# A change to a kernel

A Trainium2 kernel in raw Bass. Each change is traced through the code before it is run; then its result is given, and at the end why.

## The inputs

The reference program's inputs, by name, type and shape:

~~~text
x: float32 [8, 512, 256]
ctx_1024: float32 [8, 512, 256]
L0_xattn_Wq: float32 [256, 256]
L0_xattn_bq: float32 [256]
L0_xattn_Wk: float32 [256, 256]
L0_xattn_bk: float32 [256]
L0_xattn_Wv: float32 [256, 256]
L0_xattn_bv: float32 [256]
L0_xattn_Wo: float32 [256, 256]
L0_xattn_bo: float32 [256]
L0_ffn_W1: float32 [8, 1024, 256]
L0_ffn_b1: float32 [8, 1024]
L0_ffn_W2: float32 [8, 256, 1024]
L0_ffn_b2: float32 [8, 256]
~~~

## The kernel

This version passes the check below. Parts that the changes do not touch are left out, as marked.

~~~python
from contextlib import ExitStack
import concourse.bass as bass
from concourse import mybir
F32 = mybir.dt.float32
F32R = mybir.dt.float32r
ALU = mybir.AluOpType
ACT = mybir.ActivationFunctionType
AX = mybir.AxisListType
P = 128
B = 8
S = 512
D = 256
H = 16
HD = D // H
INTER = 1024
C = S // P
F = D // P
OC = INTER // P
QUADS = H // 4
UNITS = QUADS * 16
LEAD = 28
# ... lines 22 to 25 left out
HALF = 64
KN, KS = HALF - 1, HALF
PAIRS = H // 2
NATS = 3
# ... lines 30 to 46 stand in the diff
LAST_YT_BANKS = (4, 5)
LAST_Z_BANKS = (0, 3, 7, 2)
def xattn_ffn(nc, x, ctxT, wqT, bq, wkT, bk, wvT, bv, woT, bo, w1, b1, w2T, b2, out):
    with ExitStack() as stack:
        def sb(name, shape, dt=F32):
            return stack.enter_context(nc.sbuf_tensor(name, shape, dt))
        def pb(name):
            return stack.enter_context(nc.psum_tensor(name, [P, S], F32))
        def sem(name):
            return stack.enter_context(nc.semaphore(name))
        ident = sb("ident", [P, P])
# ... lines 58 to 62 left out
        w_hi = sb("w_hi", [P, 4, F, D], F32R)
        w_lo = sb("w_lo", [P, 4, F, D], F32R)
# ... lines 65 to 69 left out
        ctx_hi = sb("ctx_hi", [P, F, S], F32R)
        ctx_lo = sb("ctx_lo", [P, F, S], F32R)
        ctx_in = sb("ctx_in", [P, F, S])
        normed = sb("normed", [P, C, D])
        normedT_hi = sb("normedT_hi", [P, F, S], F32R)
        normedT_lo = sb("normedT_lo", [P, F, S], F32R)
# ... lines 76 to 78 left out
        rstd = [sb(f"rstd{i}", [P, C]) for i in range(2)]
        shift = [sb(f"shift{i}", [P, C]) for i in range(2)]
        hi = sb("hi", [P, 2, 2, S], F32R)
        lo = sb("lo", [P, 2, 2, S], F32R)
        qs = sb("qs", [P, PAIRS, S], F32R)
# ... lines 84 to 90 stand in the diff
        even_sum = sb("even_sum", [P, S])
        pair_ctx = sb("pair_ctx", [P, S])
        odd_sum = sb("odd_sum", [P, S])
        sums = sb("sums", [P, 32])
        inv_small = sb("inv_small", [P, 32])
        inv_sum = sb("inv_sum", [P, S])
        attnT_hi = sb("attnT_hi", [P, 2, S], F32R)
        attnT_lo = sb("attnT_lo", [P, 2, S], F32R)
        y = sb("y", [P, C, D])
        w1_in = sb("w1_in", [P, OC, D])
        w2_in = sb("w2_in", [P, OC, D])
        b1_in = sb("b1_in", [P, OC])
# ... lines 103 to 109 stand in the diff
        w_in = probs[0][:, :, :].rearrange("p w (f d) -> p w f d", f=F)
        st_bank = [pb("st0"), pb("st1")]
        nat_bank = [pb(f"nat{i}") for i in range(NATS)]
        pv_bank = pb("pv")
        misc = [pb("misc0"), pb("misc1")]
# ... lines 115 to 119 left out
        ffn_loaded = sem("ffn_loaded")
# ... lines 121 to 130 left out
        act_set = sem("act_set")
        st_done = sem("st_done")
# ... lines 133 to 140 stand in the diff
        yT_done = sem("yT_done")
        z_done = sem("z_done")
        w21_done = sem("w21_done")
        exp_done = sem("exp_done")
        xT_ready = sem("xT_ready")
        yT_ready = sem("yT_ready")
# ... lines 147 to 151 left out
        w21_hi_ready = sem("w21_hi_ready")
        w_hi_ready = sem("w_hi_ready")
        w_ready = sem("w_ready")
        even_out = sem("even_out")
# ... lines 156 to 166 stand in the diff
        y_ready = sem("y_ready")
        out_ready = sem("out_ready")
# ... lines 169 to 172 left out
        norm_ready = [sem("xnorm_ready"), sem("ynorm_ready")]
        v_stacked = sem("v_stacked")
        attn_ready = sem("attn_ready")
        ctx_ready = sem("ctx_ready")
# ... lines 177 to 188 left out
        last_wo = sem("last_wo")
        last_y = sem("last_y")
# ... lines 191 to 199 stand in the diff
            if not post and FIRST_LEAD + 2 * u < u + LEAD:
                return [(b, FIRST_LEAD + 2 * u + i) for i in range(2)]
            n = u + LEAD
# ... lines 203 to 208 stand in the diff
            if not (isinstance(value, int) and value <= 0):
                eng.wait_ge(s, value)
        def wait_apart(eng, s, value):
            wait(eng, s, value)
            if not isinstance(value, int):
                eng.sem_inc(passed[eng.engine], 1)
# ... lines 215 to 223 left out
        def _(sp):
            def load_x(b):
                sp.dma_start(x_in[:, :, :], x[b].rearrange("(p c) d -> p c d", c=C)).then_inc(x_loaded, 16)
# ... lines 227 to 236 left out
            def stack_quad(b, g):
                wait_apart(sp, st_done, UNITS * (b - 1) + 16 * g + 16)
                rows = slice(64 * (g % 2), 64 * (g % 2) + 64)
                for which, dst in ((1, ks), (0, qs)):
                    wait_apart(sp, lo_ready, 4 * b + QK_ORDER.index((which, g // 2)) + 1)
                    for s, halves in enumerate(SLOTS):
                        src = (hi, lo)[halves[which]]
# ... lines 244 to 250 stand in the diff
                             max_hi[:, :].bitcast(F32)).then_inc(max_rows, 16)
            def store_out(b, half):
                wait_apart(sp, out_ready, 2 * b + half + 1)
                sp.dma_start(out[b].rearrange("(p c) d -> p c d", c=C)[:, 2 * half:2 * half + 2, :],
                             y[:, 2 * half:2 * half + 2, :]).then_inc(stored, 16)
            def gather_sums(b, pair):
                n = 2 * b + pair
                wait_apart(sp, even_out, n + 1)
                wait_apart(sp, odd_copied, n + 1)
                wait_apart(sp, recip_ready, n)
                sp.dma_start(sums[0:64, :], even_sum[16:P:32, :]).then_inc(sums_in, 16)
                sp.dma_start(sums[64:P, :], odd_sum[0:P:32, :]).then_inc(sums_in, 16)
# ... lines 263 to 269 left out
            def spread_inverse(b, pair):
                n = 2 * b + pair
                wait_apart(sp, inv_saved, 32 * n + 32)
                wait_apart(sp, attn_ready, n)
                sp.dma_start(inv_sum[:, :],
                             inv_dram.rearrange("j t s -> (j t) s").unsqueeze(1).to_broadcast([8, HD, S]))\
# ... lines 276 to 284 stand in the diff
                    wait_apart(sp, w21_done, 2 * b)
                    wait_apart(sp, b2_part_ready, b)
                    load_ffn(b)
# ... lines 288 to 312 stand in the diff
            load_x(0)
            load_ctx(0)
            load_w(WK, wkT, const_qk)
            sp.dma_start(bqk[:, 1, :], bk).then_inc(const_qk, 16)
            load_w(WQ, wqT, const_qk)
# ... lines 318 to 341 left out
        def _(pe):
            mm = nc.tensor.matmul
            def stay_warm(n, bank):
                for _ in range(n):
                    mm(misc[bank][:, 0:P], ones[:, :], ident[:, :], start=True, stop=True)
            def nat(b, n):
                g, c, (jj, jp) = n // 16, n % 16 // 4, NAT_HEADS[n % 4]
# ... lines 349 to 357 stand in the diff
                if u % 16 == 0:
                    wait(pe, max_rows, 16 * (4 * b + g + 1))
                wait(pe, exp_done, UNITS * b + u - (2 if not prep and u >= LAST_ST + 2 else 1))
                mm(st_of(u, prep)[:, :], ks[rows, 2 * g + jj, kc * P:(kc + 1) * P], qs[rows, 2 * g + jj, :],
                   start=True, stop=True).then_inc(st_done, 1)
            def pv(b, n):
# ... lines 364 to 372 left out
                for j in range(4):
                    last = mm(pv_bank[32 * j:32 * j + 32, :], vs[:, kc, 4 * g + j, :],
                              probs[n % 2][:, j, :], start=(kc == 0), stop=(kc == 3),
                              tile_position=(0, 32 * j), skip_group_check=True)
                last.then_inc(pv_done, 1)
            def product(dst, left, right, start=True, stop=True):
                for n, (i, j) in enumerate(((0, 0), (1, 0), (0, 1))):
                    last = mm(dst, left[i], right[j], start=start and n == 0, stop=stop and n == 2)
                return last
# ... lines 382 to 402 stand in the diff
                last = product(misc[bank][:, :], halves((w_hi, w_lo), ALL, w, f, slice(m * P, (m + 1) * P)),
# ... lines 404 to 412 stand in the diff
                                   halves((w_hi, w_lo), ALL, WV, f, ALL), start=(f == 0), stop=(f == F - 1))
                if c % 2:
                    last.then_inc(v_done, 1)
# ... lines 416 to 535 stand in the diff
                            pv(b - 1, 15)
                    jobs(b, u, post, prep)
# ... lines 538 to 540 left out
            pe.wait_ge(ctx_ready, 1)
# ... lines 542 to 550 left out
            for i in (2, 3):
                for f in range(F):
                    qk(0, i, FIRST_BANKS[i], f)
            pe.wait_ge(w_ready, 3)
            for c in range(C):
                v(0, c, 6 + c // 2)
            pe.wait_ge(lo_ready, 4)
# ... lines 558 to 568 stand in the diff
            pv(LAST, 15)
            pe.wait_ge(last_comb, 1)
            pe.wait_ge(exp_done, UNITS * B)
            for c in range(C):
                last = mm(misc[LAST_SUMS_BANK][:, 8 * c:8 * c + 8], odd_sum[:, c * P:(c + 1) * P],
# ... lines 574 to 588 stand in the diff
            for c in range(C):
                wo_part(misc[LAST_WO_BANKS[c]][:, 0:D], c, 1).then_inc(last_wo, 1)
            pe.wait_ge(b2_part_ready, B)
            pe.wait_ge(w21_ready, B)
# ... lines 593 to 608 left out
        def _(act):
# ... lines 610 to 615 left out
            def xT_copy(b, f, bank):
                wait(act, xT_done, 2 * b + f + 1)
                wait(act, z_done, 2 * (b - 2))
                wait(act, qk_done, 4 * b)
                act.activation(normedT_hi[:, f, :], misc[bank][:, :], ACT.Copy).then_inc(xT_hi, 1)
            def yT_copy(b, f, bank, prep):
                wait(act, yT_done, 2 * b + f + 1)
                wait(act, qk_done, 4 * (b + 2) if prep else 0)
                wait(act, z_done, 2 * b)
                act.activation(normedT_hi[:, f, :], misc[bank][:, :], ACT.Copy).then_inc(yT_hi, 1)
# ... lines 626 to 643 left out
            def odd_quad(b, pair):
                n = 2 * b + pair
                wait(act, pv_done, 16 * b + 8 * pair + 8)
                wait(act, sums_in, 32 * n)
                act.activation(odd_sum[:, :], pv_bank[:, :], ACT.Copy).then_inc(odd_copied, 1)
            def normalise(which, b, src, c0, c1):
                wait(act, rstd_ready[which], b + 1)
                for c in range(c0, c1):
                    act.activation(normed[:, c, :], src[:, c, :], ACT.Identity, bias=shift[which][:, c:c + 1],
                                   scale=rstd[which][:, c:c + 1]).then_inc(norm_ready[which], 1)
            def b2_copy(b):
# ... lines 655 to 670 stand in the diff
                wait(act, qk_done, 4 * b)
                act.activation(ctx_hi[:, :, :], ctx_in[:, :, :], ACT.Copy).then_inc(ctx_hi_ready, 1)
            def attn_split(b, pair):
                n = 2 * b + pair
                wait(act, divided, n + 1)
                wait(act, wo_done, 2 * b)
                act.activation(attnT_hi[:, pair, :], pair_ctx[:, :], ACT.Copy).then_inc(attn_hi_ready, 1)
            def turn(b, post, prep, load):
# ... lines 679 to 685 stand in the diff
                    if prep:
                        if u == 6:
                            wait(act, xT_done, 2 * (b + 1))
# ... lines 689 to 727 stand in the diff
            act.wait_ge(dve_set, 1)
            act.wait_ge(const_qk, CONSTS_QK)
            act.activation(w_hi[:, WK], w_in[:, WK], ACT.Copy).then_inc(w_hi_ready, 1)
            ctx_split(0)
            act.activation(w_hi[:, WQ], w_in[:, WQ], ACT.Copy, scale=SCALE).then_inc(w_hi_ready, 1)
            act.activation(bqk[:, 0, :], bq_in[:, :], ACT.Copy, scale=SCALE).then_inc(act_set, 1)
# ... lines 734 to 737 left out
            xT_copy(0, 1, 3)
            hi_half(0, 1, FIRST_BANKS[1])
            act.wait_ge(const_in, CONSTS)
            act.activation(w_hi[:, WV], w_in[:, WV], ACT.Copy).then_inc(w_hi_ready, 1)
# ... lines 742 to 748 stand in the diff
            ctx_split(1)
            turns(act, turn)
            w21_copy(LAST)
            attn_split(LAST, 1)
            act.wait_ge(yT_done, 2 * LAST)
# ... lines 754 to 757 left out
        def _(dve):
            def row_max(b, n):
                g = n // 16
                wait(dve, nat_done, UNITS * b + n + 1)
# ... lines 762 to 774 stand in the diff
                    dve.bn_stats(stats[which][:, c, :], src[:, c, :]).then_inc(stat_done[which], 1)
            def aggregate(which, b):
                wait(dve, stat_done[which], 4 * b + 4)
                wait_apart(dve, norm_ready[which], 4 * b)
                for c in range(C):
                    dve.bn_aggr(mean_var[which][:, c, :], stats[which][:, c, :]).then_inc(aggr_done[which], 1)
            def lo_half(b, i, bank):
                which, m = QK_ORDER[i]
# ... lines 783 to 786 left out
            def rest(dst, src, hi_part, done):
                dve.tensor_tensor(dst, src, hi_part.bitcast(F32), ALU.subtract).then_inc(done, 1)
            def xT_rest(b, f, bank):
                wait(dve, xT_hi, 2 * b + f + 1)
                wait(dve, qk_done, 4 * b)
                wait(dve, z_done, 2 * (b - 2))
                rest(normedT_lo[:, f, :], misc[bank][:, :], normedT_hi[:, f, :], xT_ready)
            def yT_rest(b, f, bank, prep):
                wait(dve, yT_hi, 2 * b + f + 1)
                wait(dve, qk_done, 4 * (b + 2) if prep else 0)
                wait(dve, z_done, 2 * b)
                rest(normedT_lo[:, f, :], misc[bank][:, :], normedT_hi[:, f, :], yT_ready)
# ... lines 799 to 806 stand in the diff
                                         w_hi[:, w].bitcast(F32), ALU.mult, ALU.subtract).then_inc(w_ready, 1)
            def v_copy(b, half, bank):
                wait(dve, v_done, 2 * b + half + 1)
                wait(dve, v_stacked, 4 * b)
                dve.tensor_tensor(v_nat[:, 2 * half:2 * half + 2, :],
                                  misc[bank][:, :].rearrange("p (c d) -> p c d", c=2), bv_all[:, :, :].to_broadcast([P, 2, D]),
                                  ALU.add).then_inc(v_ready, 1)
            def odd_quad(b, pair):
                n = 2 * b + pair
                wait(dve, odd_copied, n + 1)
                wait(dve, even_masked, n + 1)
                wait(dve, attn_ready, n)
                dve.scalar_tensor_tensor(pair_ctx[:, :], pv_bank[:, :], half_hi[:, 0:1], even_ctx[:, :],
                                         ALU.mult, ALU.add).then_inc(odd_out, 1)
# ... lines 821 to 825 left out
            def y_half(b, half, bank):
# ... lines 827 to 833 left out
            def out_half(b, half, bank):
                wait(dve, z_done, 2 * b + half + 1)
                wait(dve, yb_ready, b + 1)
                dve.tensor_tensor(y[:, 2 * half:2 * half + 2, :],
                                  misc[bank][:, :].rearrange("p (c d) -> p c d", c=2),
# ... lines 839 to 844 stand in the diff
                    if u >= 56 and load:
                        u0, row = 56, b + 2
                    if u0 is not None:
                        if u == u0:
                            wait(dve, x_loaded, 16 * (row + 1))
                        if u in (u0, u0 + 1):
                            c = 2 * (u - u0)
# ... lines 852 to 896 stand in the diff
            dve.tensor_reduce(half_lo[:, :], halves[:, 0], AX.XY, ALU.add).then_inc(dve_set, 1)
            dve.tensor_reduce(half_hi[:, :], halves[:, 1], AX.XY, ALU.add).then_inc(dve_set, 1)
# ... lines 899 to 912 left out
            w_rest(WV)
            lo_half(0, 2, FIRST_BANKS[2])
            w_rest(WO)
            lo_half(0, 3, FIRST_BANKS[3])
# ... lines 917 to 925 stand in the diff
            dve.scalar_tensor_tensor(odd_sum[:, :], pv_bank[:, :], half_lo[:, 0:1], odd_sum[:, :],
                                     ALU.mult, ALU.add).then_inc(last_comb, 1)
            dve.wait_ge(even_masked, 2 * B)
            dve.wait_ge(attn_ready, 2 * LAST + 1)
# ... lines 930 to 967 left out
        def _(pool):
# ... lines 969 to 989 left out
            def divide(b, pair):
                n = 2 * b + pair
                wait(pool, inv_ready, 16 * n + 16)
                wait(pool, odd_out, n + 1)
                pool.tensor_tensor(pair_ctx[:, :], pair_ctx[:, :], inv_sum[:, :], ALU.mult).then_inc(divided, 1)
# ... lines 995 to 1034 left out
            def turn(b, post, prep, load):
                if not post:
                    inverse_root(0, b + 1)
# ... lines 1038 to 1055 stand in the diff
                if load:
                    inverse_root(0, b + 2)
                add_bo(b)
            pool.memset(ident[:, :], 0.0).then_inc(pool_set, 1)
# ... lines 1060 to 1109 left out
~~~

## The check

Each version is built for the chip and then run in the instruction-level simulator with its race detector on. The run must end, and the outputs must be finite and agree with the reference within bounds. A version can fail by a data race, a semaphore race, a deadlock, NaN or inf, wrong values, a read of memory that it has not written, or a refusal by the build. The simulator fills memory that was never written with NaN and refuses most reads of bytes that still belong to an earlier tile.

## Change 1, to the kernel above

~~~diff
--- before.py
+++ after.py
@@ -30,17 +30,26 @@
 LAST = B - 1
 B2_STEPS = 11
 WQ, WK, WV, WO = range(4)
-ATTN_SPLIT = 59
+ATTN_SPLIT = 58
 ST_HEADS = ((0, 0), (0, 1), (1, 0), (1, 1))
 NAT_HEADS = ((0, 1), (0, 0), (1, 1), (1, 0))
 STACKS = 2 * len(SLOTS) * 16
 QK_ORDER = ((1, 0), (1, 1), (0, 0), (0, 1))
-QK_UNITS = (8, 9, 15, 16, 17, 19, 20, 21)
 QK_BANKS = (0, 1, 0, 1)
 FIRST_BANKS = (0, 1, 4, 5)
-W21_UNITS = ((29, 31, 32, 33, 34, 35, 36, 37), (51, 53, 55, 57, 59, 60, 61, 63))
+RING = UNITS + QUADS
+STEPS = ((0, 0), (0, 1), (1, 0), (1, 1))
+K_UNITS = (4, 5, 7, 8)
+XT_UNITS = (12, 13)
+Q_UNITS = (16, 17, 19, 20)
+B2_UNIT = 22
+WO_UNITS = (24, 25, 27, 28)
+V_UNITS = (32, 33, 35, 36)
+YT_UNITS = (39, 40)
 Z_UNITS = (44, 45, 47, 48)
-HALF_UNITS = (10, 17, 20, 22)
+W21_UNITS = ({51: (0, 1), 52: (2, 3), 53: (4, 5), 55: (6, 7)},
+             {56: (0,), 57: (1, 2), 59: (3, 4), 60: (5,), 61: (6,), 63: (7,)})
+HALF_UNITS = (9, 10, 21, 22)
 LAST_ST = 42
 LAST_WO_BANKS = (4, 5, 6, 1)
 LAST_SUMS_BANK, LAST_INV_BANK = 2, 3
@@ -84,7 +93,7 @@
         ks = sb("ks", [P, PAIRS, S], F32R)
         v_nat = sb("v_nat", [P, C, D])
         vs = sb("vs", [P, C, H, 32])
-        neg_max = sb("neg_max", [P, 2, 16])
+        neg_max = sb("neg_max", [P, 2, P])
         max_hi = sb("max_hi", [16, P], F32R)
         probs = [sb(f"probs{i}", [P, 4, S]) for i in range(2)]
         even_ctx = sb("even_ctx", [P, S])
@@ -103,7 +112,6 @@
         b2_in = sb("b2_in", [1, D])
         b2_part = sb("b2_part", [P, 5, D])
         b2_all = sb("b2_all", [P, D])
-        w21_half = sb("w21_half", [P, D])
         w21_hi = sb("w21_hi", [P, F, D], F32R)
         w21_lo = sb("w21_lo", [P, F, D], F32R)
         inv_dram = nc.dram_tensor("inv_dram", (4, 2, S), F32, kind="Internal").ap()
@@ -133,8 +141,10 @@
         nat_done = sem("nat_done")
         pv_done = sem("pv_done")
         maxT_done = sem("maxT_done")
+        maxT_half = sem("maxT_half")
         xT_done = sem("xT_done")
         qk_done = sem("qk_done")
+        half_done = {job: sem(f"{job}_half_done") for job in ("k", "xT", "q", "wo", "v", "yT", "z", "w21")}
         v_done = sem("v_done")
         wo_done = sem("wo_done")
         b2_done = sem("b2_done")
@@ -156,11 +166,9 @@
         even_masked = sem("even_masked")
         odd_copied = sem("odd_copied")
         b2_ready = sem("b2_ready")
-        w21_first = sem("w21_first")
         w21_ready = sem("w21_ready")
         max_done = sem("max_done")
         lo_ready = sem("lo_ready")
-        max_ready = sem("max_ready")
         v_ready = sem("v_ready")
         odd_out = sem("odd_out")
         recip_ready = sem("recip_ready")
@@ -191,9 +199,13 @@
         last_norm = sem("last_norm")
         last_z = sem("last_z")
         passed = {e.engine: sem(f"passed_{n}") for e, n in
-                  ((nc.sync, "sp"), (nc.vector, "dve"), (nc.gpsimd, "pool"))}
-        def nat_of(n):
-            return nat_bank[n % NATS if n < UNITS - 1 else 1]
+                  ((nc.sync, "sp"), (nc.vector, "dve"), (nc.gpsimd, "pool"), (nc.tensor, "pe"))}
+        def at_nat(n):
+            return n + n // 16
+        def at_maxT(g):
+            return 17 * g + 16
+        def ring(at):
+            return nat_bank[at % NATS]
         def st_of(u, prep):
             return (st_bank + nat_bank)[u % 3] if not prep and u >= LAST_ST else st_bank[u % 2]
         def nats_of(b, u, post, prep):
@@ -203,6 +215,11 @@
             if n < UNITS:
                 return [(b, n)]
             return [(b + 1, n - UNITS)] if prep else []
+        def maxT_of(b, u, prep):
+            n = u + LEAD
+            if n % 16 or (n > UNITS and not prep):
+                return None
+            return (b, n // 16 - 1) if n <= UNITS else (b + 1, (n - UNITS) // 16 - 1)
         CONSTS_QK = 4 * 16
         CONSTS = 4 * 16
         def wait(eng, s, value):
@@ -244,7 +261,7 @@
                         sp.dma_start(dst[s:P:4, 2 * g:2 * g + 2, :].bitcast(F32),
                                      src[rows, which, g // 2, :].bitcast(F32)).then_inc(stacked[g], 16)
             def store_max(b, g):
-                wait_apart(sp, max_ready, 4 * b + g + 1)
+                wait_apart(sp, max_done, RING * b + at_maxT(g) + 1)
                 wait_apart(sp, st_done, UNITS * (b - 1) + 16 * g + 16)
                 dst = qs[KN:P:HALF, 2 * g:2 * g + 2, :].bitcast(F32)
                 sp.dma_start(dst.rearrange("a h (c t) -> a (h c) t", c=C),
@@ -276,9 +293,12 @@
                     .then_inc(inv_ready, 16)
             def turn(b, post, prep, load):
                 if post:
+                    stack_quad(b, 3)
                     gather_sums(b - 1, 1)
-                    stack_quad(b, 3)
                 store_max(b, 1)
+                if load:
+                    wait_apart(sp, norm_ready[0], 4 * (b + 2))
+                    load_x(b + 2)
                 if post:
                     save_inverse(b - 1, 1)
                     spread_inverse(b - 1, 1)
@@ -288,25 +308,23 @@
                 if prep:
                     stack_quad(b + 1, 0)
                 store_max(b, 2)
+                if prep:
+                    stack_quad(b + 1, 1)
+                gather_sums(b, 0)
                 if load:
-                    wait_apart(sp, norm_ready[0], 4 * (b + 2))
-                    load_x(b + 2)
                     wait_apart(sp, v_done, 2 * (b + 2))
                     wait_apart(sp, qk_done, 4 * (b + 2))
                     load_ctx(b + 2)
-                if prep:
-                    stack_quad(b + 1, 1)
-                gather_sums(b, 0)
                 store_max(b, 3)
                 save_inverse(b, 0)
+                spread_inverse(b, 0)
+                if prep:
+                    stack_quad(b + 1, 2)
                 if post:
                     store_out(b - 1, 0)
-                spread_inverse(b, 0)
-                if post:
                     store_out(b - 1, 1)
                 load_y(b)
                 if prep:
-                    stack_quad(b + 1, 2)
                     store_max(b + 1, 0)
             def load_w(which, src, done):
                 sp.dma_start(w_in[:, which], src.rearrange("(f p) d -> p f d", p=P)).then_inc(done, 16)
@@ -349,9 +367,16 @@
                 rows = slice(HALF * jp, HALF * jp + KN)
                 if n % 16 == 0:
                     wait(pe, stacked[g], STACKS * (b + 1))
-                wait(pe, max_done, UNITS * b + {0: -3, 1: 0, 2: -1, UNITS - 1: n - 1}.get(n, n - 2))
-                mm(nat_of(n)[:, :], qs[rows, 2 * g + jj, c * P:(c + 1) * P], ks[rows, 2 * g + jj, :],
+                at = at_nat(n)
+                wait(pe, max_done, RING * b + {0: -1, 1: 0, 2: -2}.get(at, at - 2))
+                mm(ring(at)[:, :], qs[rows, 2 * g + jj, c * P:(c + 1) * P], ks[rows, 2 * g + jj, :],
                    start=True, stop=True).then_inc(nat_done, 1)
+            def maxT(b, g, rows):
+                at = at_maxT(g)
+                wait_apart(pe, max_done, RING * b + at)
+                cols = slice(rows.start, rows.stop)
+                return nc.tensor.transpose(ring(at)[:, cols],
+                                           neg_max[rows, g % 2, :], ident[rows, cols])
             def st(b, u, prep):
                 g, kc, (jj, jp) = u // 16, u % 16 // 4, ST_HEADS[u % 4]
                 rows = slice(HALF * jp, HALF * jp + KS)
@@ -382,21 +407,29 @@
             def halves(pair, *index):
                 return [t[index] for t in pair]
             ALL = slice(None)
+            TILES = (slice(0, HALF), slice(HALF, P))
+            TERMS = ((0, 0), (1, 0), (0, 1))
+            def order(phase):
+                return (0, 1) if phase == 0 else (1, 0)
+            def crossed(job, count, phase):
+                if phase == 1:
+                    wait_apart(pe, half_done[job], count)
             def transposeT(bank, f, done):
                 for c in range(C):
                     last = nc.tensor.transpose(misc[bank][:, c * P:(c + 1) * P],
                                                normed[:, c, f * P:(f + 1) * P], ident[:, :])
                 last.then_inc(done, 1)
+            def transposed(phase, job, done):
+                for c in range(C):
+                    for t in order(phase):
+                        f, rows = t ^ phase, TILES[t]
+                        last = nc.tensor.transpose(misc[f][:, c * P + HALF * t:c * P + HALF * t + HALF],
+                                                   normed[rows, c, f * P:(f + 1) * P], ident[rows, rows])
+                        if c == C - 1:
+                            last.then_inc(done if phase else half_done[job], 1)
             def xT(b, f, bank):
                 wait(pe, norm_ready[0], 4 * b + 4)
                 transposeT(bank, f, xT_done)
-            def yT(b, f, bank):
-                wait(pe, norm_ready[1], 4 * b + 4)
-                transposeT(bank, f, yT_done)
-            def maxT(b, g, bank):
-                wait(pe, max_done, UNITS * b + 16 * g + 16)
-                nc.tensor.transpose(misc[bank][0:16, 0:P], neg_max[:, g % 2, :],
-                                    ident[:, :]).then_inc(maxT_done, 1)
             def qk(b, i, bank, f):
                 which, m = QK_ORDER[i]
                 src, w = ((normedT_hi, normedT_lo), WQ) if which == 0 else ((ctx_hi, ctx_lo), WK)
@@ -404,9 +437,31 @@
                                halves(src, ALL, f, ALL), start=(f == 0), stop=(f == F - 1))
                 if f == F - 1:
                     last.then_inc(qk_done, 1)
+            def qk_step(which, phase, f):
+                src, w = ((normedT_hi, normedT_lo), WQ) if which == 0 else ((ctx_hi, ctx_lo), WK)
+                for n, (i, j) in enumerate(TERMS):
+                    for t in order(phase):
+                        m, rows = t ^ phase, TILES[t]
+                        last = mm(misc[m][:, :], (w_hi, w_lo)[i][rows, w, f, m * P:(m + 1) * P], src[j][rows, f, :],
+                                  start=(phase == 0 and f == 0 and n == 0), stop=(phase == 1 and f == F - 1 and n == 2))
+                        if f == F - 1 and n == 2:
+                            last.then_inc(qk_done if phase else half_done["qk"[which]], 1)
+            def rows_step(job, lefts, rights, phase, s, done):
+                for f in range(F):
+                    for n, (i, j) in enumerate(TERMS):
+                        for t in order(phase):
+                            half, rows = t ^ phase, TILES[t]
+                            c = 2 * half + s
+                            last = mm(misc[half][:, s * D:(s + 1) * D], lefts[i][rows, f, c * P:(c + 1) * P],
+                                      rights[j](rows, f), start=(phase == 0 and s == 0 and f == 0 and n == 0),
+                                      stop=(phase == 1 and s == 1 and f == F - 1 and n == 2), skip_group_check=True)
+                            if s == 1 and f == F - 1 and n == 2:
+                                last.then_inc(done if phase else half_done[job], 1)
+            def weight(w):
+                return [lambda rows, f, part=part: part[rows, w, f, :] for part in (w_hi, w_lo)]
+            def merged():
+                return [lambda rows, f, part=part: part[rows, f, :] for part in (w21_hi, w21_lo)]
             def v(b, c, bank):
-                if c == 0:
-                    wait(pe, ctx_ready, b + 1)
                 for f in range(F):
                     last = product(misc[bank][:, (c % 2) * D:(c % 2 + 1) * D],
                                    halves((ctx_hi, ctx_lo), ALL, f, slice(c * P, (c + 1) * P)),
@@ -416,120 +471,105 @@
             def wo_part(dst, c, f):
                 return product(dst, halves((attnT_hi, attnT_lo), ALL, f, slice(c * P, (c + 1) * P)),
                                halves((w_hi, w_lo), ALL, WO, f, ALL), start=(f == 0), stop=(f == F - 1))
-            def wo_(b, c, bank):
-                if c == 0:
-                    wait(pe, attn_ready, 2 * b + 2)
-                for f in range(F):
-                    last = wo_part(misc[bank][:, (c % 2) * D:(c % 2 + 1) * D], c, f)
-                if c % 2:
-                    last.then_inc(wo_done, 1)
             def b2sum(b, bank):
                 wait(pe, b2_part_ready, b + 1)
                 mm(misc[bank][:, 0:D], ones[:, :], b2_part[:, 0, :], start=True, stop=True).then_inc(b2_done, 1)
             def z_part(dst, c, f, start):
                 return product(dst, halves((normedT_hi, normedT_lo), ALL, f, slice(c * P, (c + 1) * P)),
                                halves((w21_hi, w21_lo), ALL, f, ALL), start=start, stop=(f == F - 1))
-            def z(b, c, bank):
-                if c == 0:
-                    wait(pe, yT_ready, 2 * b + 2)
-                    wait(pe, w21_ready, b + 1)
-                for f in range(F):
-                    last = z_part(misc[bank][:, (c % 2) * D:(c % 2 + 1) * D], c, f, f == 0)
-                if c % 2:
-                    last.then_inc(z_done, 1)
-            def w21_part(b, n, bank):
+            def w21_part(n, bank):
                 f, o = n // OC, n % OC
-                if n == 0:
-                    wait(pe, ffn_loaded, 64 * (b + 1))
                 last = mm(misc[bank][:, 0:D], w1_in[:, o, f * P:(f + 1) * P], w2_in[:, o, :],
                           start=(o == 0), stop=(o == OC - 1))
                 if o == OC - 1:
                     last.then_inc(w21_done, 1)
+            def w21_step(phase, o):
+                for t in order(phase):
+                    f, rows = t ^ phase, TILES[t]
+                    last = mm(misc[f][:, 0:D], w1_in[rows, o, f * P:(f + 1) * P], w2_in[rows, o, :],
+                              start=(phase == 0 and o == 0), stop=(phase == 1 and o == OC - 1))
+                    if o == OC - 1:
+                        last.then_inc(w21_done if phase else half_done["w21"], 1)
             def jobs(b, u, post, prep):
-                if prep:
-                    if u == 0:
-                        wait(pe, max_ready, 4 * b + 1)
-                        wait(pe, w21_first, b + (0 if post else 1))
-                    if u in (0, 1):
-                        v(b + 1, u, 1)
-                    if u == 3:
+                if prep and u in K_UNITS:
+                    phase, f = STEPS[K_UNITS.index(u)]
+                    if u == K_UNITS[0]:
+                        wait(pe, w21_ready, b if post else 1)
+                        wait(pe, v_ready, 2 * b + 2)
+                        wait(pe, ctx_ready, b + 2)
+                    if f == 0:
+                        crossed("k", 2 * b + 2, phase)
+                    qk_step(1, phase, f)
+                if prep and u in XT_UNITS:
+                    phase = XT_UNITS.index(u)
+                    if phase == 0:
+                        wait(pe, lo_ready, 4 * b + 6)
+                        wait_apart(pe, norm_ready[0], 4 * b + 8)
+                    crossed("xT", 2 * b + 2, phase)
+                    transposed(phase, "xT", xT_done)
+                if prep and u in Q_UNITS:
+                    phase, f = STEPS[Q_UNITS.index(u)]
+                    if u == Q_UNITS[0]:
+                        wait(pe, xT_ready, 2 * b + 4)
+                    if f == 0:
+                        crossed("q", 2 * b + 2, phase)
+                    qk_step(0, phase, f)
+                if post and u in WO_UNITS:
+                    phase, half = STEPS[WO_UNITS.index(u)]
+                    if u == WO_UNITS[0]:
+                        wait(pe, b2_ready, b)
+                        wait(pe, lo_ready, 4 * b + 8 if prep else 0)
+                        wait(pe, attn_ready, 2 * b)
+                    if half == 0:
+                        crossed("wo", 2 * b, phase)
+                    rows_step("wo", (attnT_hi, attnT_lo), weight(WO), phase, half, wo_done)
+                if prep and u in V_UNITS:
+                    phase, half = STEPS[V_UNITS.index(u)]
+                    if u == V_UNITS[0]:
+                        wait(pe, y_ready, 2 * b if post else 0)
+                        wait(pe, lo_ready, 4 * b + 8)
+                    if half == 0:
+                        crossed("v", 2 * b + 2, phase)
+                    rows_step("v", (ctx_hi, ctx_lo), weight(WV), phase, half, v_done)
+                if post and u in YT_UNITS:
+                    phase = YT_UNITS.index(u)
+                    if phase == 0:
+                        wait(pe, v_ready, 2 * b + 4 if prep else 0)
+                        wait(pe, y_ready, 2 * b)
+                        wait_apart(pe, norm_ready[1], 4 * b)
+                    crossed("yT", 2 * b, phase)
+                    transposed(phase, "yT", yT_done)
+                if post and u in Z_UNITS:
+                    phase, half = STEPS[Z_UNITS.index(u)]
+                    if u == Z_UNITS[0]:
+                        wait(pe, yT_ready, 2 * b)
                         wait(pe, w21_ready, b)
-                    if u in (3, 4):
-                        v(b + 1, u - 1, 0)
-                if u == 7:
-                    wait(pe, max_ready, 4 * b + 1)
-                    wait(pe, v_ready, 2 * b + 3 if prep else 0)
-                    maxT(b, 1, 1)
-                if prep:
-                    if u == 11:
-                        wait(pe, max_ready, 4 * b + 2)
-                        xT(b + 1, 0, 1)
-                    if u == 12:
-                        wait(pe, lo_ready, 4 * b + 5)
-                        xT(b + 1, 1, 0)
-                    if u in QK_UNITS:
-                        i, f = QK_UNITS.index(u) // 2, QK_UNITS.index(u) % 2
-                        if u == QK_UNITS[0]:
-                            wait(pe, v_ready, 2 * b + 4)
-                        if i in (1, 2) and f == 0:
-                            wait(pe, xT_ready, 2 * b + 2 + i)
-                        if i == 3 and f == 0:
-                            wait(pe, lo_ready, 4 * b + 6)
-                        qk(b + 1, i, QK_BANKS[i], f)
-                if u == 23:
-                    wait(pe, lo_ready, 4 * b + 7 if prep else 0)
-                    wait(pe, w21_ready, b)
-                    maxT(b, 2, 0)
-                if post:
-                    if u == 24:
-                        wait(pe, lo_ready, 4 * b + 8 if prep else 0)
-                        wait(pe, max_ready, 4 * b + 2)
-                    if u in (24, 25):
-                        wo_(b - 1, u - 24, 1)
-                    if u == 27:
-                        wait(pe, max_ready, 4 * b + 3)
-                    if u in (27, 28):
-                        wo_(b - 1, u - 25, 0)
-                    if u == 31:
-                        wait(pe, y_ready, 2 * b)
-                        b2sum(b - 1, 0)
-                if post and u in W21_UNITS[0]:
-                    n = W21_UNITS[0].index(u)
-                    if n == 0:
-                        wait(pe, y_ready, 2 * b - 1)
-                    w21_part(b, n, 1)
-                if post:
-                    if u == 36:
-                        wait(pe, b2_ready, b)
-                        yT(b - 1, 0, 0)
-                    if u == 39:
-                        wait(pe, w21_first, b + 1)
-                        yT(b - 1, 1, 1)
-                if u == 40:
-                    wait(pe, yT_ready, 2 * b - 1 if post else 0)
-                    wait(pe, max_ready, 4 * b + 3)
-                    maxT(b, 3, 0)
-                if post and u in Z_UNITS:
-                    c = Z_UNITS.index(u)
-                    if c == 0:
-                        wait(pe, max_ready, 4 * b + 4)
-                    z(b - 1, c, c // 2)
-                if u in W21_UNITS[1]:
-                    n = W21_UNITS[1].index(u)
-                    if n == 0:
-                        wait(pe, out_ready, 2 * b - 1 if post else 0)
-                        wait(pe, max_ready, 4 * b + 4)
-                    w21_part(b, OC + n, 0)
-                if u == 54 and prep:
-                    wait(pe, out_ready, 2 * b if post else 0)
-                    wait(pe, w21_first, b + 1)
-                    maxT(b + 1, 0, 1)
+                    if half == 0:
+                        crossed("z", 2 * b, phase)
+                    rows_step("z", (normedT_hi, normedT_lo), merged(), phase, half, z_done)
+                for phase in range(2):
+                    for o in W21_UNITS[phase].get(u, ()) if post else ():
+                        if phase == 0 and o == 0:
+                            wait(pe, out_ready, 2 * b)
+                            wait(pe, ffn_loaded, 64 * (b + 1))
+                        if o == 0:
+                            crossed("w21", 2 * b, phase)
+                        w21_step(phase, o)
             def turn(b, post, prep, load):
                 for u in range(UNITS):
+                    turned = maxT_of(b, u, prep)
+                    if turned:
+                        maxT(*turned, TILES[1]).then_inc(maxT_half, 1)
                     st(b, u, prep)
                     for row, n in nats_of(b, u, post, prep):
                         nat(row, n)
+                    if turned:
+                        wait_apart(pe, maxT_half, 4 * turned[0] + turned[1])
+                        maxT(*turned, TILES[0]).then_inc(maxT_done, 1)
                     if u % 4 == 2:
+                        if post and u == B2_UNIT:
+                            wait(pe, lo_ready, 4 * b + 7 if prep else 0)
+                            b2sum(b - 1, 0)
                         if u > 4:
                             pv(b, u // 4 - 1)
                         elif post:
@@ -558,11 +598,13 @@
             pe.wait_ge(dve_set, 5)
             pe.wait_ge(v_ready, 2)
             for n in range(FIRST_LEAD):
+                if n == 16:
+                    maxT(0, 0, slice(0, P)).then_inc(maxT_done, 1)
                 nat(0, n)
-                if n < OC:
-                    w21_part(0, n, 1)
-                if n == 17:
-                    maxT(0, 0, 0)
+                if n == 0:
+                    pe.wait_ge(ffn_loaded, 64)
+                if n < F * OC:
+                    w21_part(n, n // OC)
             pe.wait_ge(rows_set, 2)
             pe.wait_ge(ones_in, 16)
             turns(pe, turn)
@@ -574,15 +616,17 @@
                           pick[:, :, :].rearrange("p j t -> p (j t)"), start=True, stop=True)
             last.then_inc(last_sums, 1)
             pe.wait_ge(attn_ready, 2 * LAST + 1)
-            pe.wait_ge(max_done, UNITS * B)
+            pe.wait_ge(max_done, RING * B)
             pe.wait_ge(out_ready, 2 * LAST)
-            for c in range(C):
+            for c in range(C - 1):
                 wo_part(misc[LAST_WO_BANKS[c]][:, 0:D], c, 0)
             pe.wait_ge(last_recip, 1)
             for c in range(C):
                 last = mm(misc[LAST_INV_BANK][:, c * P:(c + 1) * P],
                           even_sum[:, c * P:(c + 1) * P], ident[:, :], start=True, stop=True)
             last.then_inc(last_inv, 1)
+            pe.wait_ge(w21_ready, B)
+            wo_part(misc[LAST_WO_BANKS[C - 1]][:, 0:D], C - 1, 0)
             pe.wait_ge(odd_out, 2 * B)
             stay_warm(10, 7)
             pe.wait_ge(last_attn, 1)
@@ -655,16 +699,11 @@
                 wait(act, b2_done, b + 1)
                 wait(act, yb_ready, b)
                 act.activation(b2_all[:, :], misc[0][:, 0:D], ACT.Copy).then_inc(b2_ready, 1)
-            def w21_copy_first(b):
-                wait(act, w21_done, 2 * b + 1)
-                wait(act, w21_ready, b)
-                act.activation(w21_half[:, :], misc[1][:, 0:D], ACT.Copy).then_inc(w21_first, 1)
             def w21_copy(b):
                 wait(act, z_done, 2 * b)
-                wait(act, w21_first, b + 1)
-                act.activation(w21_hi[:, 0, :], w21_half[:, :], ACT.Copy).then_inc(w21_hi_ready, 1)
                 wait(act, w21_done, 2 * b + 2)
-                act.activation(w21_hi[:, 1, :], misc[0][:, 0:D], ACT.Copy).then_inc(w21_hi_ready, 1)
+                for f in range(F):
+                    act.activation(w21_hi[:, f, :], misc[f][:, 0:D], ACT.Copy).then_inc(w21_hi_ready, 1)
             def ctx_split(b):
                 wait(act, ctx_loaded, 16 * (b + 1))
                 wait(act, v_done, 2 * b)
@@ -679,7 +718,7 @@
                 for u in range(UNITS):
                     exp(b, u, prep)
                     if post:
-                        if u == 0:
+                        if u == 0 and not (isinstance(b, int) and b == 1):
                             w21_copy(b - 1)
                         if u == 3:
                             odd_quad(b - 1, 1)
@@ -689,39 +728,34 @@
                             wait(act, yT_done, 2 * (b - 1) if post else 0)
                         if u in (6, 7):
                             normalise(0, b + 1, x_in, 2 * (u - 6), 2 * (u - 6) + 2)
-                        if u in (12, 13):
-                            f = u - 12
-                            xT_copy(b + 1, f, 1 - f)
+                        if u in (14, 15):
+                            xT_copy(b + 1, u - 14, u - 14)
                         if u in HALF_UNITS:
                             i = HALF_UNITS.index(u)
                             hi_half(b + 1, i, QK_BANKS[i])
+                    if post and u == 18:
+                        attn_split(b - 1, 1)
                     if u in (19, 51):
                         even_quad(b, u // 32)
-                    if u in (22, 54):
+                    if post and u == 23:
+                        b2_copy(b - 1)
+                    if u in (24, 54):
                         mask_even(b, u // 32)
                     if not prep and u == 57:
                         wait(act, sums_in, 32 * (2 * b + 1))
                         act.activation(odd_sum[:, :], even_sum[:, :], ACT.Copy,
                                        scale=half_hi[:, 0:1]).then_inc(last_even, 1)
+                    if u == 35:
+                        odd_quad(b, 0)
                     if post:
-                        if u == 32:
-                            b2_copy(b - 1)
-                        if u == 33:
+                        if u == 36:
                             wait(act, xT_done, 2 * (b + 2) if prep else 0)
                             wait(act, yT_done, 2 * (b - 1))
-                        if u in (33, 34):
-                            normalise(1, b - 1, y, 2 * (u - 33), 2 * (u - 33) + 2)
-                        if u == 37:
-                            yT_copy(b - 1, 0, 0, prep)
-                    if u == 35:
-                        odd_quad(b, 0)
-                    if post and u == 38:
-                        w21_copy_first(b)
-                    if post and u == 40:
-                        yT_copy(b - 1, 1, 1, prep)
-                    if post and u == 21:
-                        attn_split(b - 1, 1)
-                    if load and u == 43:
+                        if u in (36, 37):
+                            normalise(1, b - 1, y, 2 * (u - 36), 2 * (u - 36) + 2)
+                        if u in (41, 42):
+                            yT_copy(b - 1, u - 41, u - 41, prep)
+                    if load and u == 50:
                         ctx_split(b + 2)
                     if u == ATTN_SPLIT:
                         attn_split(b, 0)
@@ -742,7 +776,7 @@
             hi_half(0, 2, FIRST_BANKS[2])
             act.activation(w_hi[:, WO], w_in[:, WO], ACT.Copy).then_inc(w_hi_ready, 1)
             hi_half(0, 3, FIRST_BANKS[3])
-            w21_copy_first(0)
+            w21_copy(0)
             act.wait_ge(dve_set, 4)
             act.wait_ge(w_ready, 4)
             act.wait_ge(ctx_loaded, 32)
@@ -762,13 +796,13 @@
                 if n % 16 == 0:
                     wait(dve, maxT_done, 4 * b + g - 1)
                 jj, jp = NAT_HEADS[n % 4]
-                at = 8 * jp + 4 * jj + n % 16 // 4
-                dve.tensor_reduce(neg_max[:, g % 2, at:at + 1], nat_of(n)[:, :], AX.X, ALU.max,
+                col = 8 * jp + 4 * jj + n % 16 // 4
+                dve.tensor_reduce(neg_max[:, g % 2, col:col + 1], ring(at_nat(n))[:, :], AX.X, ALU.max,
                                   negate=True).then_inc(max_done, 1)
-            def max_halves(b, g, bank):
+            def max_row(b, g):
                 wait(dve, maxT_done, 4 * b + g + 1)
                 wait(dve, max_rows, 16 * (4 * b + g))
-                dve.tensor_copy(max_hi[:, :], misc[bank][0:16, 0:P]).then_inc(max_ready, 1)
+                dve.tensor_copy(max_hi[:, :], ring(at_maxT(g))[0:16, 0:P]).then_inc(max_done, 1)
             def statistics(which, b, src, c0, c1):
                 wait(dve, aggr_done[which], 4 * b)
                 for c in range(c0, c1):
@@ -799,8 +833,8 @@
             def w21_rest(b):
                 wait(dve, w21_hi_ready, 2 * b + 2)
                 wait(dve, z_done, 2 * b)
-                dve.tensor_tensor(w21_lo[:, 0, :], w21_half[:, :], w21_hi[:, 0, :].bitcast(F32), ALU.subtract)
-                rest(w21_lo[:, 1, :], misc[0][:, 0:D], w21_hi[:, 1, :], w21_ready)
+                dve.tensor_tensor(w21_lo[:, 0, :], misc[0][:, 0:D], w21_hi[:, 0, :].bitcast(F32), ALU.subtract)
+                rest(w21_lo[:, 1, :], misc[1][:, 0:D], w21_hi[:, 1, :], w21_ready)
             def w_rest(w):
                 wait(dve, w_hi_ready, (WK, WQ, WV, WO).index(w) + 1)
                 dve.scalar_tensor_tensor(w_lo[:, w], w_in[:, w], SCALE if w == WQ else 1.0,
@@ -839,6 +873,9 @@
                                   y[:, 2 * half:2 * half + 2, :], ALU.add).then_inc(out_ready, 1)
             def turn(b, post, prep, load):
                 for u in range(UNITS):
+                    turned = maxT_of(b, u, prep)
+                    if turned:
+                        max_row(*turned)
                     for row, n in nats_of(b, u, post, prep):
                         row_max(row, n)
                     u0, row = (0, b + 1) if not post else (None, None)
@@ -852,45 +889,35 @@
                             statistics(0, row, x_in, c, c + 2)
                         if u == u0 + 2:
                             aggregate(0, row)
+                    if post and u == 1 and not (isinstance(b, int) and b == 1):
+                        w21_rest(b - 1)
                     if post:
                         if u == 3:
                             odd_quad(b - 1, 1)
                         if u == 11:
                             invert(b - 1, 1)
-                    if prep and u in (3, 5):
-                        v_copy(b + 1, (u - 3) // 2, (5 - u) // 2)
-                    if post and u == 1:
-                        w21_rest(b - 1)
-                    if u == 8:
-                        max_halves(b, 1, 1)
-                    if prep and u in (13, 14):
-                        xT_rest(b + 1, u - 13, 14 - u)
-                    if post and u in (38, 41):
-                        f = (u - 38) // 3
-                        yT_rest(b - 1, f, f, prep)
                     if prep and u in HALF_UNITS:
                         i = HALF_UNITS.index(u)
                         lo_half(b + 1, i, QK_BANKS[i])
-                    if u == 24:
-                        max_halves(b, 2, 0)
+                    if prep and u in (14, 15):
+                        xT_rest(b + 1, u - 14, u - 14)
                     if post:
-                        if u in (26, 29):
-                            half = (u - 26) // 3
-                            y_half(b - 1, half, 1 - half)
-                        if u == 30:
+                        if u in (29, 30):
+                            y_half(b - 1, u - 29, u - 29)
+                        if u == 31:
                             aggregate(1, b - 1)
                     if u == 35:
                         odd_quad(b, 0)
-                    if u == 41:
-                        max_halves(b, 3, 0)
-                    if post and u in (46, 49):
-                        half = (u - 46) // 3
-                        out_half(b - 1, half, half)
-                    if u == 44:
+                    if prep and u in (37, 38):
+                        v_copy(b + 1, u - 37, u - 37)
+                    if post and u in (42, 43):
+                        yT_rest(b - 1, u - 42, u - 42, prep)
+                    if u == 45:
                         invert(b, 0)
-                    if u == 55 and prep:
-                        max_halves(b + 1, 0, 1)
+                    if post and u in (49, 50):
+                        out_half(b - 1, u - 49, u - 49)
             dve.memset(ones[:, :], 1.0).then_inc(dve_set, 1)
+            dve.memset(neg_max[:, :, :], 0.0)
             dve.memset(ks[:, :, :].bitcast(F32), 0.0).then_inc(dve_set, 1)
             dve.wait_ge(pool_set, 3)
             halves = ident[:, :].rearrange("p (j h d) -> p h j d", j=4, h=2)
@@ -917,9 +944,10 @@
             v_copy(0, 0, 6)
             v_copy(0, 1, 7)
             for n in range(FIRST_LEAD):
+                if n == 16:
+                    max_row(0, 0)
                 row_max(0, n)
-                if n == 18:
-                    max_halves(0, 0, 0)
+            w21_rest(0)
             turns(dve, turn)
             dve.wait_ge(pv_done, 16 * B)
             dve.wait_ge(last_even, 1)
@@ -1038,18 +1066,16 @@
                 if post:
                     v_stack(b, 3)
                     divide(b - 1, 1)
-                if prep:
-                    v_stack(b + 1, 0)
-                if post:
                     attn_rest(b - 1, 1)
                     inverse_root(1, b - 1)
                     add_b2(b - 1)
                 if prep:
+                    v_stack(b + 1, 0)
                     v_stack(b + 1, 1)
+                b2_parts(b)
+                divide(b, 0)
                 if load:
                     ctx_rest(b + 2)
-                b2_parts(b)
-                divide(b, 0)
                 attn_rest(b, 0)
                 if prep:
                     v_stack(b + 1, 2)
~~~

### Trace

1. Hunks in order.
 - Constants: `RING = 68`, unit lists, `HALF_UNITS`; `QK_UNITS` removed.
 - `neg_max` grows to [P,2,P] (+896 B); `w21_half` goes (-1024 B).
 - Semaphores: `maxT_half` and eight `half_done` added; `w21_first` and `max_ready` removed; `passed` gains PE.
 - `nat_of` becomes `ring(at)`; `maxT_of` is new.
 - SP: `store_max` waits `max_done`; `stack_quad`, `load_x`, `store_out` move.
 - PE: `maxT` moves into the nat banks; k, xT, q, wo, v, yT, z, w21 become row-tiled steps on `misc[0]`/`misc[1]`.
 - PE prologue and tail: both w21 halves run early; the last `wo_part` is delayed.
 - ACT, DVE and Pool: jobs move; `w21_copy` reads both misc banks.

2. Ring count. Row b makes 64 nats and 4 maxTs, each followed by one `max_done`, so 68. Nat n has index n + n//16; maxT g has 17g+16. DVE does `max_row(*turned)` before `row_max(row, n)`, so group 0 gives 16 increments, then index 16, then nat 16 at 17. `store_max` waits 68b+17g+17, exactly after `max_row`. The tail `RING * B` is 544 = 8·68. The counts agree.

3. Does a ring bank get overwritten before its read? Index at uses bank at%3, and `at - 2` means index at-3 was read. Across rows, index 67 is bank 1, 66 bank 0, 65 bank 2. Index 0 waits 68b-1 (66 read), index 1 waits 68b (67 read), index 2 waits 68b-2 (65 read). Closed by `{0: -1, 1: 0, 2: -2}`.

4. The Trainium skill's PSUM page says different row tiles may not write one bank at the same time. maxT writes columns 64:128 from tile 1, then 0:64 from tile 0. Between them stands `wait_apart(pe, maxT_half, 4 * turned[0] + turned[1])`. Row 0 group 0 is whole and adds no half, so (0,1) waits 1, (0,2) waits 2, (1,0) waits 4: right. The transpose output is 128 partitions by 64 columns, all of neg_max's columns, and `dve.memset(neg_max[:, :, :], 0.0)` fills columns 16 to 127. That memset has no increment, but later in-order DVE increments, which PE waits on, cover it.

5. Reuse of `neg_max[g % 2]`: row_max at n%16==0 waits `maxT_done, 4 * b + g - 1`, which covers group g-2. The tile-0 transpose follows the half wait, so both reads are over.

6. When is maxT issued? u+28 = 32, 48, 64, 80 gives u = 4, 20, 36, 52. At u=4 it waits 68b+33, so nats 0..31 must be issued earlier. In later turns u=3 issues nat 31. In turn 0 the nats run two per unit from `FIRST_LEAD + 2 * u`; by u=4 at most FIRST_LEAD+8 are issued, so FIRST_LEAD must be at least 24. Its line is among lines 22 to 25, left out. The old `n == 18` inside `range(FIRST_LEAD)` only shows more than 18. At 24, doubling ends exactly at u=4. This stays open: a smaller value would deadlock.

7. Row-tiled steps. In phase 0 tile t writes bank t; in phase 1 tile t writes bank 1-t. `crossed` waits half_done, which gains two per job. For k in turn 0 the target is 2·0+2 = 2; turn 3 gives 8; turn 6 gives 14. For wo in turn 1 it is 2, in turn 7 it is 14. w21 in turn 1 waits 2, and the prologue's `w21_part` adds none. All correct. In phase 1 the order (1,0) finishes bank 0 first, matching consumers' half 0 first; the skill states that matmuls complete in program order.

8. Accumulation in `rows_step`: start is set once per bank at s=0, f=0, n=0. The s=1 columns then have clear bits and overwrite, since `first_mm` clears the whole bank over the written quadrants. Every output is 128 partitions. Later terms add. `qk_step` and `w21_step` also start once per bank. Operands at partitions 0 or 64 match between left and right.

9. Bank hand-over on misc, turn 3.
 - k at 4 waits `w21_ready` 3, `v_ready` 8, `ctx_ready` 5.
 - xT waits `lo_ready` 18; q waits `xT_ready` 10; b2sum waits `lo_ready` 19, the bank-0 half.
 - wo waits `b2_ready` 3 and `lo_ready` 20; v waits `y_ready` 6.
 - yT waits `v_ready` 10; z waits `yT_ready` 6; w21 waits `out_ready` 6.
 - Turn 7 has no k, so does b2sum overwrite w21's bank early? `maxT(7,1)` at u=4 waits for DVE's row_max of u=3, which follows `w21_rest(6)` at u=1, itself after ACT's copies. Ordered.

10. `yT_copy(b-1)` waits `qk_done` only to 4(b+1), although q of row b+1 reads normedT. yT itself comes after v's `wait(pe, lo_ready, 4 * b + 8)`, and ACT waits `yT_done`, so q is over.

11. Last row: st at u=44 uses nat0, and nat 63 (index 66) is also bank 0 now. PE's maxT at u=36 waited 68·7+67, so index 66 was read. The tail's `misc[1]` part waits `w21_ready, B`. DVE's final `w21_rest` is in lines left out, so its place before the `last_wo` work cannot be seen.

12. w21 for row 0: prologue PE fills misc[0] and misc[1], ACT's `w21_copy(0)` waits `w21_done` 2, DVE's `w21_rest(0)` follows. Turn 1 skips the copy by `isinstance(b, int) and b == 1`, on ACT and DVE alike. `turns` is left out; if b=1 were a register, the guard would fail and row 0 would be copied twice from reused banks. The guard makes sense only with turn 1 peeled.

13. Deadlock walk, middle turn.
 - SP: `stack_quad(b,3)`, gather (ACT u=3), `store_max(b,1)` (DVE u=4), load_x (ACT u=7), save_inverse (DVE u=11), `stack_quad(b+1,0)` (DVE u=21), `store_max(b,2)` before PE u=32, load_ctx (PE u=36), `store_max(b,3)` before PE u=48, and `store_max(b+1,0)` after DVE u=52. `max_row` at 36 needs `store_max(b,2)`, already past.
 - Pool: divide(b-1,1), attn_rest (ACT u=18) feeds wo at 24; inverse_root (DVE u=31) feeds ACT u=36; v_stack follows v_copy at 38; ctx_rest (ACT u=50) precedes attn_rest(b,0), whose split is at u=58. No cycle appears.

14. Buffers moved: `load_x(b+2)` waits norm 4(b+2); `ctx_split(b+2)` at u=50 waits `v_done` for row b+1, finished at u=36. Both hold. SBUF shrinks.

15. Weighing: no printed line yields a fault. The riskiest new access is the two-tile transpose into one ring bank, closed by the `maxT_half` wait. The remaining doubts are FIRST_LEAD (a hang in turn 0), the peeling in `turns` and DVE's tail. The forecast is a pass, with a hang as the likeliest alternative.

Verdict before the run: it passes the check (chance of passing: 69 in 100).

### Result

The version passed the check. It also gave the right result on a Trainium2 chip.

## Why change 1 passed

A near version failed with a data race:

~~~text
PsumBankConflict: PSUM bank conflict (core 0): PE WRITE(nat0) and the earlier PE WRITE(nat0) both use PSUM bank 2, partitions 0-31, and nothing orders them: the earlier instruction is PE instruction #134 and engine PE is only synchronized with PE instructions through #133. PSUM collision: two Tensor Engine matmuls from different row tiles (stationary operands at SBUF partitions 64 and 0, tiling mode 64x128) write the same PSUM bank quadrant (partitions 0-127 and 0-127) without ordering. The PE array runs different row tiles of one tiling mode concurrently; on trn2 this is NRT error 1004 (PSUM_COLLISION) at 4 or more fp32 columns per matmul and silently wrong sums at 1-2 columns.
[cut]
~~~

From that version to this one (the hunks that bear on the fault; 2 others are left out):

~~~diff
--- before.py
+++ after.py
@@ -142,4 +142,5 @@
         pv_done = sem("pv_done")
         maxT_done = sem("maxT_done")
+        maxT_half = sem("maxT_half")
         xT_done = sem("xT_done")
         qk_done = sem("qk_done")
@@ -199,5 +200,5 @@
         last_z = sem("last_z")
         passed = {e.engine: sem(f"passed_{n}") for e, n in
-                  ((nc.sync, "sp"), (nc.vector, "dve"), (nc.gpsimd, "pool"))}
+                  ((nc.sync, "sp"), (nc.vector, "dve"), (nc.gpsimd, "pool"), (nc.tensor, "pe"))}
         def at_nat(n):
             return n + n // 16
@@ -373,5 +374,5 @@
             def maxT(b, g, rows):
                 at = at_maxT(g)
-                wait(pe, max_done, RING * b + at)
+                wait_apart(pe, max_done, RING * b + at)
                 cols = slice(rows.start, rows.stop)
                 return nc.tensor.transpose(ring(at)[:, cols],
@@ -413,5 +414,5 @@
             def crossed(job, count, phase):
                 if phase == 1:
-                    wait(pe, half_done[job], count)
+                    wait_apart(pe, half_done[job], count)
             def transposeT(bank, f, done):
                 for c in range(C):
@@ -559,9 +560,10 @@
                     turned = maxT_of(b, u, prep)
                     if turned:
-                        maxT(*turned, TILES[1])
+                        maxT(*turned, TILES[1]).then_inc(maxT_half, 1)
                     st(b, u, prep)
                     for row, n in nats_of(b, u, post, prep):
                         nat(row, n)
                     if turned:
+                        wait_apart(pe, maxT_half, 4 * turned[0] + turned[1])
                         maxT(*turned, TILES[0]).then_inc(maxT_done, 1)
                     if u % 4 == 2:
~~~

The rule comes from a skill page (PSUM) and from the message: two TensorE writes from different row tiles may not use one bank at the same time, and software must order them. The change could most easily break this in the halved `maxT`. `TILES[1]` reads partitions 64 to 127, `TILES[0]` reads 0 to 63, and both write `ring(at_maxT(g))`.

`wait_apart(pe, maxT_half, 4 * turned[0] + turned[1])` holds tile 0 back until the increment on the tile 1 transpose has arrived. Row 0's group 0 is written whole, so the targets run 1, 2, 3, then 4 for (1, 0).

The near version had neither the increment nor the wait. Its message names two PE writes to nat0, with stationary operands at partitions 64 and 0. The first halved transpose has index 33, and 33 % 3 = 0, which is nat0, so that is likely the pair; the message gives no source lines. The earlier nat in that bank, index 30, is covered by the wait for 33 `max_done`.

The projection steps are kept apart by `crossed`. The switch from `wait` to `wait_apart`, with PE added to `passed`, matters only where the target is not a Python int; what it alone prevents is not run.

The trace in hindsight. Step 4 decided it: it found the two row tiles in one ring bank and the `maxT_half` wait between them, with targets 1, 2 and 4 that recount correctly. Step 7 did the same for `half_done`. 

Step 6 rested on `FIRST_LEAD`, which is left out. The pass settles that it is at least 24, since a smaller value would stop PE at u=4. Step 11 left the place of DVE's last `w21_rest` open, and step 12 left the peeling of turn 1 in `turns` open; the pass shows that neither breaks the check, without showing the lines.

To carry over. When a full-height TensorE operation is split into row tiles that write one PSUM bank, check that a completion wait or an explicit drain stands between each pair of tiles in that bank, and recount a wait's target from the first split use.
